# A change to a kernel

A Trainium2 kernel in raw Bass. Each change is traced through the code before it is run; then its result is given, and at the end why.

## The inputs

From the reference program:

~~~python
kernel_name = 'mk_conv_preact_d2_conv_nhwc64_85dc10'
_drawn_inputs = setup_inputs
def setup_inputs(seed: int = 0):
    np.random.seed(seed)
    _w = jnp.asarray
    def _rec_inputs():
        import jax
        import jax.numpy as jnp
        _gk = jax.random.key(seed)
        x = -0.000125 + 0.9999 * jax.random.normal(jax.random.fold_in(_gk, 1), (8, 256, 256, 64), jnp.float32)
        return x
    x = _rec_inputs()
    def _L0_conv_setup():
        import jax, jax.numpy as jnp
        import numpy as np
        MODES = 16
        DIMS = 2
        WIDTH = 64
        key = jax.random.key(seed)
        k1, k2, k3, k4 = jax.random.split(key, 4)
        scale = 1.0 / (np.sqrt(2.0) * WIDTH * WIDTH)
        bound = np.sqrt(1.0 / WIDTH)
        x = jax.random.normal(k1, (8, 256, 256, WIDTH), dtype=jnp.float32)
        conv = scale * jax.random.normal(k2, (2, MODES, MODES, WIDTH, WIDTH), dtype=jnp.float32)
        skip_kernel = jax.random.uniform(k3, (WIDTH, WIDTH), minval=-bound, maxval=bound, dtype=jnp.float32)
        skip_bias = jax.random.uniform(k4, (WIDTH,), minval=-bound, maxval=bound, dtype=jnp.float32)
        return {'x': x, 'conv': conv, 'skip_kernel': skip_kernel, 'skip_bias': skip_bias}
    _L0_conv_all = _L0_conv_setup()
    _L0_conv_in = {k: v for k, v in _L0_conv_all.items() if k in ('conv', 'skip_kernel', 'skip_bias', )}
    del _L0_conv_all
    def _L1_conv_setup():
        import jax, jax.numpy as jnp
        import numpy as np
        def _complex_matmul_2d(a, w):
            wr, wi = (w[..., 0], w[..., 1])
            ar, ai = (jnp.real(a), jnp.imag(a))
            out_r = jnp.einsum('bixy,ioxy->boxy', ar, wr) - jnp.einsum('bixy,ioxy->boxy', ai, wi)
            out_i = jnp.einsum('bixy,ioxy->boxy', ai, wr) + jnp.einsum('bixy,ioxy->boxy', ar, wi)
            return out_r + 1j * out_i
        key = jax.random.key(seed)
        ks = jax.random.split(key, 5)
        B, M, N, C, NM = (16, 256, 256, 64, 32)
        x = jax.random.normal(ks[0], (B, M, N, C), dtype=jnp.float32)
        fw_scale = 1.0 / (C * C) ** 0.5 * 0.5
        fw1 = jax.random.normal(ks[1], (C, C, NM, NM, 2), dtype=jnp.float32) * fw_scale
        fw2 = jax.random.normal(ks[2], (C, C, NM, NM, 2), dtype=jnp.float32) * fw_scale
        W = jax.random.normal(ks[3], (C, C), dtype=jnp.float32) * (1.0 / C ** 0.5)
        b = jnp.zeros((C,), dtype=jnp.float32)
        return {'x': x, 'fw1': fw1, 'fw2': fw2, 'W': W, 'b': b}
    _L1_conv_all = _L1_conv_setup()
    _L1_conv_in = {k: v for k, v in _L1_conv_all.items() if k in ('fw1', 'fw2', 'W', 'b', )}
    del _L1_conv_all
    return {
        "x": x,
        "L0_conv_conv": _L0_conv_in["conv"],
        "L0_conv_skip_kernel": _L0_conv_in["skip_kernel"],
        "L0_conv_skip_bias": _L0_conv_in["skip_bias"],
        "L1_conv_fw1": _L1_conv_in["fw1"],
        "L1_conv_fw2": _L1_conv_in["fw2"],
        "L1_conv_W": _L1_conv_in["W"],
        "L1_conv_b": _L1_conv_in["b"],
    }
def setup_inputs(seed=0):
    import zlib
    import numpy as np
    out = dict(_drawn_inputs(seed))
    spreads = {'L1_conv_b': (0.0, 0.1)}
    factors = {'L0_conv_conv': 200.0, 'L1_conv_fw1': 200.0, 'L1_conv_fw2': 200.0, 'L1_conv_W': 200.0}
    for name, (base, spread) in spreads.items():
        noise = np.random.default_rng([zlib.crc32(name.encode()), seed]).standard_normal(out[name].shape)
        drawn = base * np.exp(spread * noise) if base else spread * noise
        out[name] = jnp.asarray(drawn.astype(out[name].dtype))
    for name, factor in factors.items():
        out[name] = (out[name] * factor).astype(out[name].dtype)
    return out
~~~

## The kernel

This version passes the check below. Parts that the changes do not touch are left out, as marked.

~~~python
from contextlib import ExitStack
import numpy as np
import concourse.bass as bass
from concourse import mybir
F32 = mybir.dt.float32
F16 = mybir.dt.float16
ALU = mybir.AluOpType
ACT = mybir.ActivationFunctionType
AX = mybir.AxisListType
N = 256
C = 64
P = 128
HALVES = N // P
K0 = 16
K1 = 32
EPS = 1e-5
CW = 16
SLOTS = 4
# ... lines 19 to 22 left out
class Memory:
    def __init__(self, nc):
        self.nc, self.stack = nc, ExitStack()
    def sb(self, name, shape, dt=F32):
        return self.stack.enter_context(self.nc.sbuf_tensor(name, shape, dt))
    def ps(self, name, shape, dt=F32):
        return self.stack.enter_context(self.nc.psum_tensor(name, shape, dt))
    def sem(self, name):
        return self.stack.enter_context(self.nc.semaphore(name))
# ... lines 32 to 37 left out
        landed = m.sem("constants_landed")
        with nc.Block() as block:
            @block.sync
            def _(sp):
                for dst, src in pairs:
                    sp.dma_start(dst, src).then_inc(landed, 16)
                sp.wait_ge(landed, 16 * len(pairs))
def pass_1(nc, B, x, modes_x, gram, rows_dft, cols_dft):
    with Memory(nc) as m:
        stage = [m.sb(f"stage{s}", [P, CW, C]) for s in range(SLOTS)]
        parts = [m.sb(f"parts{i}", [P, HALVES, P, 2 * C], F16) for i in range(2)]
        rows = m.sb("rows", [P, HALVES, 2, 2, K1, C], F16)
# ... lines 50 to 53 left out
        landed = [m.sem(f"chunk_landed{s}") for s in range(SLOTS)]
# ... lines 55 to 65 left out
        block = m.stack.enter_context(nc.Block())
        @block.sync
        def _(sp):
            with sp.Fori(0, B) as b:
                for wh in range(HALVES):
                    for k in range(CPH):
                        hh, w0 = divmod(k * CW, P)
                        c = wh * CPH + k
                        sp.wait_ge(split_done, b * (2 * CPH) + c + 1)
                        sp.dma_start(
                            stage[c % SLOTS][:, :, :],
                            x[bass.ds(b, 1), hh * P:(hh + 1) * P, wh * P + w0:wh * P + w0 + CW, :]
                            .rearrange("o h w c -> h (o w) c"),
                        ).then_inc(landed[c % SLOTS], 16)
# ... lines 80 to 202 left out
def norm_0(nc, B, gram, apply, modes_x, planes_d, x1_modes, w):
    MODES = K0 * K0
    MC = 64
    MB = 32
    xm = x1_modes
    with Memory(nc) as m:
        products = m.sb("products", [P, B, C])
        scratch = m.sb("scratch", [P, B, C])
# ... lines 211 to 219 left out
        weights = [m.sb(f"weights{i}", [P, MC, C]) for i in range(2)]
        S = m.sb("S", [C, B, 2, K0, K0])
        S_weighted = m.sb("S_weighted", [C, B, 2, K0, K0])
        S_real = m.sb("S_real", [C, B, 2, K0, K0])
# ... lines 224 to 230 stand in the diff
        ps_apply = [m.ps(f"ps_apply{i}", [P, 512]) for i in range(2)]
        ps_plane = [m.ps(f"ps_plane{i}", [P, 3, C]) for i in range(2)]
# ... lines 233 to 249 left out
        AGA_ready = m.sem("AGA_ready")
# ... lines 251 to 256 stand in the diff
        x1_ready = m.sem("x1_ready")
        x1_copied = m.sem("x1_copied")
        chain = m.sem("vector_chain")
        block = m.stack.enter_context(nc.Block())
        BANKS = MODES // MB
        @block.sync
        def _(sp):
            for b in range(B):
                for d in range(2):
                    sp.dma_start(xm[d * C:(d + 1) * C, b, :, :, :], modes_x[b]).then_inc(modes_landed, 16)
            for k in range(MODES // MC):
                if k >= 2:
                    sp.wait_ge(mix_ready, (k - 1) * MC // MB)
                for r in range(2):
                    sp.dma_start(
                        weights[k % 2][r * C:(r + 1) * C, :, :],
                        w["conv"][r].rearrange("x y i o -> i (x y) o")[:, k * MC:(k + 1) * MC, :],
# ... lines 274 to 303 stand in the diff
                act.wait_ge(var_ready, n + 1)
                nc.scalar.activation(std[0:P >> n, :], var[0:P >> n, :], ACT.Sqrt).then_inc(std_ready, 1)
                if n == 1:
                    break
                for t in range(4 * B):
                    b, q = divmod(t, 4)
                    act.wait_ge(U_ready, t + 1)
                    nc.scalar.activation(xm[0:C, b, :, :, :].rearrange("c x r y -> c (x r y)")[:, q * 512:(q + 1) * 512],
                                         ps_apply[t % 2][0:C, :], ACT.Copy).then_inc(U_taken, 1)
# ... lines 313 to 321 stand in the diff
            def step(ins):
# ... lines 323 to 422 left out
        def _(pe):
# ... lines 424 to 462 left out
            pe.wait_ge(S_ready, 1)
# ... lines 464 to 470 stand in the diff
                last.then_inc(plane_ready, 1)
# ... lines 472 to 474 left out
def mixing_1(nc, B, x1_modes, fw, mixed):
    KC = 2
    SL = 2
    MG = K1 // 4
    R = 2 * 2 * B
    with Memory(nc) as m:
        weights = [m.sb(f"fw{i}", [P, C, KC, 2 * K1]) for i in range(SL)]
        blocks = [m.sb(f"blocks{i}", [P, 2, B, 2, K1]) for i in range(2)]
        out = [m.sb(f"mix_out{i}", [P, MG, 2 * C]) for i in range(2)]
        zeros = m.sb("mix_zeros", [2 * B, K1 * 2 * C])
        ps = [[m.ps(f"mix_ps{i}{h}", [P, MG // 2, 2 * C]) for h in range(2)] for i in range(2)]
        landed = [m.sem(f"fw_landed{i}") for i in range(SL)]
        zeroed = m.sem("zeroed")
        zeros_stored = m.sem("mix_zeros_stored")
        placed = m.sem("placed")
        ready = m.sem("mix1_ready")
        taken_low = m.sem("mix1_taken_low")
# ... lines 492 to 521 stand in the diff
                                              x1_modes[rows, :, bass.ds(t * TURN + i, 1), :, :]
                                              .rearrange("p b o r y -> p b (o r y)")).then_inc(placed, 1)
# ... lines 524 to 534 stand in the diff
                    for h in range(2):
                        for j in range(4):
                            for g in range(h * MG // 2, (h + 1) * MG // 2):
                                y = MG * j + g
# ... lines 539 to 545 stand in the diff
            return [slice(32 * j, 32 * j + R) for j in range(4)] if R < 32 else [slice(0, P)]
        @block.scalar
        def _(act):
            act.sem_inc(taken_low, 2)
            for i in range(2):
                act.sem_inc(stored[i], 1)
# ... lines 552 to 558 stand in the diff
                    last.then_inc(taken_low, 1)
# ... lines 560 to 572 stand in the diff
        def _(dve):
            dve.sem_inc(taken_high, 2)
# ... lines 575 to 596 stand in the diff
        landed = [m.sem(f"raw_landed{i}") for i in range(2)]
        combined = m.sem("combined")
        summed = m.sem("summed")
# ... lines 600 to 657 stand in the diff
                b, s = divmod(n, STEPS)
                if s == 0:
                    pe.wait_ge(summed, 2 * (b + 1))
# ... lines 661 to 669 stand in the diff
                if n + 1 < B * STEPS:
                    turn(n + 1)
                pe.wait_ge(turn_taken, n + 1)
# ... lines 673 to 712 stand in the diff
ROWS = ROWS_1 + 2 * K0 - 1
AGAIN = ROWS
R0 = ROWS - ROWS_1
TILE_0 = 3 * R0 - 1
WB = 128
BLOCKS = N // WB
COPIES = 4
W2 = 32
UW = 8
UNITS = W2 // UW
CHUNKS = HALVES * N // W2
U = CHUNKS * UNITS
UB = U // BLOCKS
X_SLOTS = 4
# ... lines 727 to 737 stand in the diff
        tile_0 = [m.sb(f"tile_0{t}", [TILE_0, WB, C], F16) for t in range(BLOCKS)]
        x_in = [m.sb(f"x_in{i}", [P, W2, C]) for i in range(X_SLOTS)]
        turned = [m.sb(f"x_turned{i}", [P, 2, UW // 2, P], F16) for i in range(2)]
        relu = [m.sb(f"relu{i}", [P, UW, C]) for i in range(2)]
        y_out = [m.sb(f"y_out{i}", [P, W2, C]) for i in range(Y_SLOTS)]
        ps_col = [m.ps(f"ps_col{i}", [P, GC, WB]) for i in range(2)]
# ... lines 744 to 753 stand in the diff
        tiles_filled = m.sem("tiles_filled")
        x_landed = [m.sem(f"x_landed{i}") for i in range(X_SLOTS)]
        turn_ready = m.sem("x_turn_ready")
# ... lines 757 to 762 left out
        y_stored = [m.sem(f"y_stored{i}") for i in range(Y_SLOTS)]
# ... lines 764 to 786 stand in the diff
        def _(sp):
            def load(b, ch):
                wq, hh = chunk_at(ch)
                sp.wait_ge(turn_ready, (b * CHUNKS + ch + 1) * UNITS)
# ... lines 791 to 796 stand in the diff
                for dst, src in ((low[AGAIN:], high[SIN_1:ROWS_1]), (zero[0:R0], high[COS_0:ROWS]),
                                 (zero[R0:2 * R0], low[COS_0:ROWS]), (zero[2 * R0:], high[COS_0 + 1:ROWS])):
                    sp.dma_start(dst, src).then_inc(tiles_filled, 16)
            def image(b, last):
                for ch in range(CHUNKS):
                    wq, hh = chunk_at(ch)
                    sp.wait_ge(y_done, b * U + (ch + 1) * UNITS + 2)
                    sp.dma_start(y[bass.ds(b, 1), hh * P:(hh + 1) * P, wq * W2:(wq + 1) * W2, :]
                                 .rearrange("o h w c -> h (o w) c"),
                                 y_out[ch % Y_SLOTS][:, :, :]).then_inc(y_stored[ch % Y_SLOTS], 16)
                    if ch + X_SLOTS < CHUNKS:
# ... lines 808 to 819 stand in the diff
            with sp.Fori(0, B - 1) as b:
                image(b, False)
# ... lines 822 to 848 stand in the diff
                                     scale=1 / 16).then_inc(col_high, 1)
            def split(b, u):
                act.wait_ge(turn_ready, b * U + u + 1 + X_SLOTS * UNITS)
                act.wait_ge(y_ready, b * U + u + 1)
                nc.scalar.activation(turned[u % 2][:, 0, :, :], ps_turn[u % 2][:, :, :], ACT.Copy).then_inc(turn_high, 1)
            def image(b, last):
                for u in range(U):
# ... lines 856 to 861 left out
                    nc.scalar.activation(relu[u % 2][:, :, :], ps_wave[u % 2][:, :, :], ACT.Relu,
                                         scale=1 / 16).then_inc(relu_ready, 1)
                    if group_of(u):
                        ahead, t, g = group_of(u)
                        if not ahead:
# ... lines 867 to 884 stand in the diff
            with act.Fori(0, B - 1) as b:
                image(b, False)
# ... lines 887 to 900 stand in the diff
                                               scalar=1 / 16, in1=columns_of(high_tile[t], g)[0:ROWS],
                                               op0=ALU.mult, op1=ALU.subtract).then_inc(col_taken, 1)
            def split(b, u):
                dve.wait_ge(turn_high, b * U + u + 1)
                v = turned[u % 2]
                nc.vector.tensor_tensor(v[:, 1, :, :], ps_turn[u % 2][:, :, :], v[:, 0, :, :],
                                        ALU.subtract).then_inc(turn_split, 1)
            def image(b, last):
                for u in range(U):
# ... lines 910 to 913 left out
                    ch, j = divmod(u, UNITS)
# ... lines 915 to 920 left out
                    if j == 0:
                        dve.wait_ge(y_stored[ch % Y_SLOTS], b * (16 * CHUNKS // Y_SLOTS) + 16 * (ch // Y_SLOTS) + 1)
                    dve.wait_ge(relu_ready, b * U + u + 3)
                    dve.wait_ge(y_ready, b * U + u + 3)
                    nc.vector.scalar_tensor_tensor(out=y_out[ch % Y_SLOTS][:, j * UW:(j + 1) * UW, :]
                                                   .rearrange("p w c -> p (w c)"),
# ... lines 927 to 936 stand in the diff
            with dve.Fori(0, B - 1) as b:
                image(b, False)
# ... lines 939 to 945 stand in the diff
                ch, j = divmod(u, UNITS)
                if j == 0:
                    pe.wait_ge(x_landed[ch % X_SLOTS], 16 * (b * (CHUNKS // X_SLOTS) + ch // X_SLOTS + 1))
                pe.wait_ge(turn_split, b * U + u + 1)
                for k in range(UW // 2):
                    at = j * UW + 2 * k
                    last = nc.tensor.transpose(ps_turn[u % 2][:, k, :], x_in[ch % X_SLOTS][:, at:at + 2, :]
                                               .rearrange("p w c -> p (w c)"), w["eye"][:, :])
                last.then_inc(turn_ready, 1)
# ... lines 955 to 968 stand in the diff
                    wq, hh = chunk_at(ch)
                    t = u // UB
                    w0 = wq * W2 + j * UW - t * WB
                    high, low, zero = (v[t][:, w0:w0 + UW, :] for v in (high_tile, low_tile, tile_0))
# ... lines 973 to 1005 left out
def dft_constants():
# ... lines 1007 to 1027 left out
    rows = parts(np.concatenate([np.cos(a), -np.sin(a[1:])], 0))
    high, low = rows[:, :, 0], rows[:, :, 1]
# ... lines 1030 to 1033 left out
    high, low = (np.concatenate([v[:K0], v[SIN_1:SIN_1 + K0 - 1]], 0) for v in (high, low))
    t["waves_h0"] = np.concatenate([high, high, low[1:]], 0)
    t["eye_16"] = np.eye(P, dtype=np.float16)
    eye = np.eye(P, dtype=np.float32)
# ... lines 1038 to 1045 left out
def prepare(nc, w):
    with Memory(nc) as m:
        done = m.sem("prepared")
        block = m.stack.enter_context(nc.Block())
        @block.vector
# ... lines 1051 to 1057 stand in the diff
                                        ALU.add).then_inc(done, 1)
            dve.wait_ge(done, 5)
            nc.vector.tensor_scalar(project[re, 1, im], project[re, 0, re], -1.0, None, ALU.mult).then_inc(done, 1)
# ... lines 1061 to 1069 stand in the diff
        for name, shape in (("skip", [P, C]), ("W", [P, C]), ("project", [P, 2, 2 * C]), ("skip_bias", [C, 1]),
# ... lines 1071 to 1078 left out
        apply = m.sb("apply", [P, B, 2, P], F16)
# ... lines 1080 to 1097 left out
    def take(name, a, kind="ExternalInput"):
        a = np.ascontiguousarray(a)
        arrays[name] = a
        return nc.dram_tensor(name, a.shape, mybir.dt.from_np(a.dtype), kind=kind).ap()
# ... lines 1102 to 1106 left out
~~~

## The check

Each version is built for the chip and then run in the instruction-level simulator with its race detector on. The run must end, and the outputs must be finite and agree with the reference within bounds. A version can fail by a data race, a semaphore race, a deadlock, NaN or inf, wrong values, a read of memory that it has not written, or a refusal by the build. The simulator fills memory that was never written with NaN and refuses most reads of bytes that still belong to an earlier tile.

## Change 1, to the kernel above

~~~diff
--- before.py
+++ after.py
@@ -224,7 +224,8 @@
         cross = m.sb("cross", [C, 2, K0, K0])
         cross_sum = m.sb("cross_sum", [C, B])
         planes = [m.sb(f"planes{i}", [P, 3, C]) for i in range(2)]
-        zeros = m.sb("zeros", [ROWS - COS_0, (K1 - K0) * C])
+        plane_parts = [m.sb(f"plane_parts{i}", [P, 3, 2, C], F16) for i in range(2)]
+        zeros = m.sb("zeros", [K1 - K0, 4, (ROWS - COS_0) * C], F16)
         ps_products = m.ps("ps_products", [P, 512])
         ps_small = m.ps("ps_small", [P, 512])
         ps_mix = [m.ps(f"ps_mix{i}", [P, 512]) for i in range(2)]
@@ -251,6 +252,7 @@
         square_ready = m.sem("square_ready")
         plane_ready = m.sem("plane_ready")
         plane_taken = m.sem("plane_taken")
+        plane_split = m.sem("norm_plane_split")
         plane_stored = [m.sem(f"plane_stored{i}") for i in range(2)]
         zeroed = m.sem("plane_zeroed")
         zeros_stored = m.sem("zeros_stored")
@@ -274,30 +276,36 @@
                     ).then_inc(weights_landed[k % 2], 16)
             for n in range(2 * B):
                 b, q = divmod(n, 2)
-                sp.wait_ge(plane_taken, n + 1)
+                sp.wait_ge(plane_split, n + 1)
                 x0 = q * K0 // 2
+                first = 1 if q == 0 else 0
                 for g in range(2):
-                    sp.dma_start(planes_d[b, g, COS_0 + x0:COS_0 + x0 + K0 // 2, 0:K0, :],
-                                 planes[n % 2][:, g, :]).then_inc(plane_stored[n % 2], 16)
-                    first = 1 if q == 0 else 0
-                    sp.dma_start(planes_d[b, g, SIN_0 + x0 + first - 1:SIN_0 + x0 + K0 // 2 - 1, 0:K0, :],
-                                 planes[n % 2][first * K0:, g + 1, :]).then_inc(plane_stored[n % 2], 16)
+                    for part in range(2):
+                        rows = planes_d[b, part, g].rearrange("y k c -> k y c")
+                        sp.dma_start(rows[COS_0 + x0:COS_0 + x0 + K0 // 2, 0:K0, :],
+                                     plane_parts[n % 2][:, g, part, :]).then_inc(plane_stored[n % 2], 16)
+                        sp.dma_start(rows[SIN_0 + x0 + first - 1:SIN_0 + x0 + K0 // 2 - 1, 0:K0, :],
+                                     plane_parts[n % 2][first * K0:, g + 1, part, :]).then_inc(plane_stored[n % 2], 16)
             for i in range(2):
-                sp.wait_ge(plane_stored[i], 64 * B)
+                sp.wait_ge(plane_stored[i], 128 * B)
             sp.wait_ge(x1_ready, 1)
             sp.dma_start(xm[C:2 * C, :, :, :, :], xm[0:C, :, :, :, :]).then_inc(x1_copied, 16)
             sp.wait_ge(x1_copied, 16)
         @block.gpsimd
         def _(pool):
-            nc.gpsimd.memset(zeros[:, :], 0.0).then_inc(zeroed, 1)
+            nc.gpsimd.memset(zeros[:, :, :], 0.0).then_inc(zeroed, 1)
             for d, other in ((slice(0, C), slice(C, P)), (slice(C, P), slice(0, C))):
-                nc.gpsimd.memset(apply[d, :, :, other], 0.0)
-            pool.wait_ge(zeroed, 1)
+                nc.gpsimd.memset(apply[d, :, :, other], 0.0).then_inc(zeroed, 1)
+            pool.wait_ge(zeroed, 3)
             for b in range(B):
-                for g in range(2):
-                    pool.dma_start(planes_d[b, g, COS_0:ROWS, K0:K1, :].rearrange("k y c -> k (y c)"),
-                                   zeros[:, :]).then_inc(zeros_stored, 16)
-            pool.wait_ge(zeros_stored, 16 * 2 * B)
+                pool.dma_start(planes_d[b, :, :, K0:K1, COS_0:ROWS, :].rearrange("q g y k c -> y (q g) (k c)"),
+                               zeros[:, :, :]).then_inc(zeros_stored, 16)
+            for t in range(2 * B):
+                pool.wait_ge(plane_taken, 2 * (t + 1))
+                v = plane_parts[t % 2]
+                nc.gpsimd.tensor_tensor(v[:, :, 1, :], planes[t % 2][:, :, :], v[:, :, 0, :],
+                                        ALU.subtract).then_inc(plane_split, 1)
+            pool.wait_ge(zeros_stored, 16 * B)
         @block.scalar
         def _(act):
             for n in range(2):
@@ -313,9 +321,10 @@
                 for t in range(2 * B):
                     act.wait_ge(plane_ready, t + 1)
                     if t >= 2:
-                        act.wait_ge(plane_stored[t % 2], 64 * (t // 2))
-                    nc.scalar.activation(planes[t % 2][:, :, :], ps_plane[t % 2][:, :, :],
-                                         ACT.Copy).then_inc(plane_taken, 1)
+                        act.wait_ge(plane_stored[t % 2], 128 * (t // 2))
+                        act.wait_ge(plane_split, t - 1)
+                    for dst in (plane_parts[t % 2][:, :, 0, :], planes[t % 2][:, :, :]):
+                        nc.scalar.activation(dst, ps_plane[t % 2][:, :, :], ACT.Copy).then_inc(plane_taken, 1)
         @block.vector
         def _(dve):
             count = [0]
@@ -464,7 +473,7 @@
             for t in range(2 * B):
                 b, q = divmod(t, 2)
                 if t >= 2:
-                    pe.wait_ge(plane_taken, t - 1)
+                    pe.wait_ge(plane_taken, 2 * (t - 1))
                 for plane, (r, eye) in enumerate(((0, "eye"), (1, "eye"), (0, "minus_eye"))):
                     src = S[:, b, r, q * (K0 // 2):(q + 1) * (K0 // 2), :].rearrange("c x y -> c (x y)")
                     last = nc.tensor.matmul(ps_plane[t % 2][:, plane, :], src, w[eye][0:C, 0:C], start=True, stop=True)
@@ -492,30 +501,31 @@
         taken_high = m.sem("mix1_taken_high")
         stored = [m.sem(f"mix1_stored{i}") for i in range(2)]
         block = m.stack.enter_context(nc.Block())
-        TURN = SL * KC
+        TURN = 8
+        AHEAD = SL * KC
         @block.sync
         def _(sp):
             with sp.Fori(0, K1 // TURN) as t:
-                for i in range(SL):
-                    at = sp.snap((t * SL + i) * (KC * 2 * K1))
+                for i in range(TURN // KC):
+                    at = sp.snap((t * (TURN // KC) + i) * (KC * 2 * K1))
                     sp.wait_ge(ready, t * TURN + (i + 1) * KC)
                     for f in range(2):
-                        sp.dma_start(weights[i][f * C:(f + 1) * C, :, :, :].rearrange("i o x y -> i o (x y)"),
+                        sp.dma_start(weights[i % SL][f * C:(f + 1) * C, :, :, :].rearrange("i o x y -> i o (x y)"),
                                      fw[f].rearrange("i o x y r -> i o (x y r)")
                                      [:, :, bass.ds(at, KC * 2 * K1)],
-                                     ).then_inc(landed[i], 16)
+                                     ).then_inc(landed[i % SL], 16)
         @block.gpsimd
         def _(pool):
             for i in range(2):
                 nc.gpsimd.memset(blocks[i][:, :, :, :, :], 0.0).then_inc(zeroed, 1)
             nc.gpsimd.memset(zeros[:, :], 0.0).then_inc(zeroed, 1)
             pool.wait_ge(zeroed, 3)
-            for f, k in ((0, K1), (1, 0)):
-                pool.dma_start(mixed[f, :, :, k, :, :].rearrange("b r y w -> (b r) (y w)"),
-                               zeros[:, :]).then_inc(zeros_stored, 16)
+            for f, x in ((0, K1 // TURN), (1, 0)):
+                pool.dma_start(mixed[f, :, :, x, :, 0, :].rearrange("b r y w -> (b r) y w"),
+                               zeros[:, :].rearrange("p (y w) -> p y w", w=2 * C)).then_inc(zeros_stored, 16)
             with pool.Fori(0, K1 // TURN) as t:
                 for i in range(TURN):
-                    pool.wait_ge(ready, t * TURN + i + 1 + TURN - 2)
+                    pool.wait_ge(ready, t * TURN + i + 1 + AHEAD - 2)
                     for f in range(2):
                         rows = slice(f * C, (f + 1) * C)
                         nc.gpsimd.tensor_copy(blocks[i % 2][rows, f, :, :, :].rearrange("p b r y -> p b (r y)"),
@@ -524,11 +534,12 @@
             pool.wait_ge(zeros_stored, 32)
         @block.tensor
         def _(pe):
-            pe.sem_inc(ready, TURN)
+            pe.sem_inc(ready, AHEAD)
             with pe.Fori(0, K1 // TURN) as t:
                 for i in range(TURN):
                     if i % KC == 0:
-                        pe.wait_ge(landed[i // KC], 32 * (t + 1))
+                        chunk = i // KC
+                        pe.wait_ge(landed[chunk % SL], 32 * (t * (TURN // AHEAD) + chunk // SL + 1))
                     pe.wait_ge(placed, 2 * (t * TURN + i + 1))
                     pe.wait_ge(taken_low, t * TURN + i + 1)
                     pe.wait_ge(taken_high, t * TURN + i + 1)
@@ -539,7 +550,7 @@
                                 last = nc.tensor.matmul(
                                     ps[i % 2][h][32 * j:32 * j + R, g % (MG // 2), :],
                                     blocks[i % 2][:, :, :, :, y].rearrange("p f b r -> p (f b r)"),
-                                    weights[i // KC][:, :, i % KC, 2 * y:2 * y + 2],
+                                    weights[i // KC % SL][:, :, i % KC, 2 * y:2 * y + 2],
                                     start=True, stop=True, tile_position=(0, 32 * j))
                     last.then_inc(ready, 1)
         def quadrants():
@@ -552,7 +563,7 @@
             with act.Fori(0, K1 // TURN) as t:
                 for i in range(TURN):
                     x = t * TURN + i
-                    act.wait_ge(ready, x + 1 + TURN)
+                    act.wait_ge(ready, x + 1 + AHEAD)
                     act.wait_ge(stored[i % 2], t * (128 * TURN // 2) + 128 * (i // 2) + 1)
                     for rows in quadrants():
                         last = nc.scalar.activation(out[i % 2][rows, 0:MG // 2, :], ps[i % 2][0][rows, :, :], ACT.Copy)
@@ -560,13 +571,13 @@
                     act.wait_ge(taken_low, x + 3)
                     act.wait_ge(taken_high, x + 3)
                     for f in range(2):
-                        k = x if f == 0 else K1 - x
+                        k, q = (t, i) if f == 0 else (K1 // TURN - (i > 0) - t, -i % TURN)
                         for j in range(4):
                             act.dma_start(
-                                mixed[f].rearrange("b r k y w -> (b r) k (y w)")
-                                [:, bass.ds(k, 1), j * MG * 2 * C:(j + 1) * MG * 2 * C].rearrange("p o w -> p (o w)"),
-                                out[i % 2][32 * j + f * R // 2:32 * j + (f + 1) * R // 2, :, :]
-                                .rearrange("p g w -> p (g w)")).then_inc(stored[i % 2], 16)
+                                mixed[f].rearrange("b r x y q w -> (b r) x y q w")
+                                [:, bass.ds(k, 1), j * MG:(j + 1) * MG, q, :].rearrange("p o y w -> p (o y) w"),
+                                out[i % 2][32 * j + f * R // 2:32 * j + (f + 1) * R // 2, :, :],
+                                ).then_inc(stored[i % 2], 16)
             for i in range(2):
                 act.wait_ge(stored[i], 128 * (K1 // 2) + 1)
         @block.vector
@@ -575,22 +586,24 @@
             with dve.Fori(0, K1 // TURN) as t:
                 for i in range(TURN):
                     x = t * TURN + i
-                    dve.wait_ge(ready, x + 1 + TURN)
+                    dve.wait_ge(ready, x + 1 + AHEAD)
                     dve.wait_ge(stored[i % 2], t * (128 * TURN // 2) + 128 * (i // 2) + 1)
                     for rows in quadrants():
                         last = nc.vector.tensor_copy(out[i % 2][rows, MG // 2:, :], ps[i % 2][1][rows, :, :])
                     last.then_inc(taken_high, 1)
+PROJECT_SCALE = 1.0 / (N * float(np.sqrt(np.float32(N * (N // 2 + 1)))))
 def project_1(nc, B, mixed, planes_d, w):
     Q = K1 // 4 + 1
     STEP = 3
     STEPS = 2 * Q // STEP
-    SCALE = 1.0 / (N * float(np.sqrt(np.float32(N * (N // 2 + 1)))))
+    LOADS = 4
+    STORES = 11
     with Memory(nc) as m:
         raw = [m.sb(f"raw{i}", [P, 2, 2, Q, C, 2]) for i in range(2)]
         T = [m.sb(f"T{f}", [P, Q, 2, C]) for f in range(2)]
-        GH = m.sb("GH", [P, Q, 2, 2, C])
+        GH = [m.sb(f"GH{i}", [P, Q, 2, 2, C]) for i in range(2)]
         turned = [m.sb(f"turned{i}", [P, STEP, P]) for i in range(2)]
-        out = [m.sb(f"project_out{i}", [P, Q, 2, 2, C]) for i in range(2)]
+        out = [m.sb(f"project_out{i}", [P, 2, 2, 2, Q, C], F16) for i in range(2)]
         ps_turn = [m.ps(f"ps_turn{i}", [P, STEP, P]) for i in range(2)]
         ps_out = [m.ps(f"ps_out{i}", [P, STEP, 2, C]) for i in range(4)]
         cleared = m.sem("raw_cleared")
@@ -600,58 +613,86 @@
         turn_ready = m.sem("turn_ready")
         turn_taken = m.sem("turn_taken")
         out_ready = m.sem("out_ready")
+        out_high = m.sem("out_high")
         out_taken = m.sem("out_taken")
-        biased = m.sem("biased")
         stored = [m.sem(f"planes_stored{i}") for i in range(2)]
         block = m.stack.enter_context(nc.Block())
+        def out_slots(b, s):
+            h, q = divmod(s * STEP, Q)
+            return [out[b % 2][:, h, part, :, q:q + STEP, :] for part in range(2)]
         @block.sync
         def _(sp):
+            def load(b):
+                v = raw[b % 2]
+                for f in range(2):
+                    src = mixed[f, b].rearrange("r x y q w -> (x y) r (q w)")
+                    sp.dma_start(v[:, f, :, 0:Q - 1, :, :].rearrange("p r k o w -> p r (k o w)"),
+                                 src[0:P]).then_inc(landed[b % 2], 16)
+                    sp.dma_start(v[0:K1, f, :, Q - 1, :, :].rearrange("p r o w -> p r (o w)"),
+                                 src[P:, :, 0:2 * C]).then_inc(landed[b % 2], 16)
+            for b in range(min(B, 2)):
+                sp.wait_ge(cleared, b + 1)
+                load(b)
             for b in range(B):
-                if b < 2:
-                    sp.wait_ge(cleared, b + 1)
-                else:
-                    sp.wait_ge(combined, 4 * (b - 1))
-                for f in range(2):
-                    for r in range(2):
-                        src = mixed[f, b, r]
-                        sp.dma_start(
-                            raw[b % 2][:, f, r, 0:Q - 1, :, :].rearrange("p k o w -> p k (o w)"),
-                            src[0:K1].rearrange("(k x) y w -> (x y) k w", x=4)).then_inc(landed[b % 2], 16)
-                        sp.dma_start(
-                            raw[b % 2][0:K1, f, r, Q - 1, :, :].rearrange("p o w -> p (o w)"),
-                            src[K1]).then_inc(landed[b % 2], 16)
+                sp.wait_ge(out_taken, (b + 1) * STEPS)
+                v = out[b % 2]
+                dst = planes_d[b].rearrange("q g y k c -> y (q g) (k c)")
+                PX = (Q - 1) * C
+                G, H = (v[:, h, :, :, :, :].rearrange("p q g k c -> p (q g) (k c)") for h in range(2))
+                stores = [
+                    (dst[:, :, K1 * C:SIN_1 * C], G[0:K1, :, PX:]),
+                    (dst[:, :, SIN_1 * C:SIN_1 * C + PX - C], H[0:K1, :, C:PX]),
+                    (dst[:, :, (ROWS_1 - 1) * C:ROWS_1 * C], H[0:K1, :, PX:])]
+                for g in range(4):
+                    stores.append((dst[:, g, 0:4 * PX].rearrange("y (x k) -> x y k", x=4), G[:, g, 0:PX]))
+                    stores.append((dst[:, g, SIN_1 * C + PX - C:SIN_1 * C + 4 * PX - C]
+                                   .rearrange("y (x k) -> x y k", x=3), H[K1:, g, 0:PX]))
+                for rows, src in stores:
+                    sp.dma_start(rows, src).then_inc(stored[b % 2], 16)
+                if b + 2 < B:
+                    load(b + 2)
+            for i in range(min(B, 2)):
+                sp.wait_ge(stored[i], 16 * STORES * ((B - i + 1) // 2))
         @block.vector
         def _(dve):
+            def combine(b):
+                dve.wait_ge(landed[b % 2], 16 * LOADS * (b // 2 + 1))
+                v = raw[b % 2]
+                if b >= 1:
+                    dve.wait_ge(summed, 2 * b)
+                for f in range(2):
+                    nc.vector.tensor_tensor(T[f][:, :, 0, :], v[:, f, 0, :, :, 0], v[:, f, 1, :, :, 1],
+                                            ALU.subtract).then_inc(combined, 1)
+                    nc.vector.tensor_tensor(T[f][:, :, 1, :], v[:, f, 0, :, :, 1], v[:, f, 1, :, :, 0],
+                                            ALU.add).then_inc(combined, 1)
+            def add_up(b):
+                dve.wait_ge(combined, 4 * (b + 1))
+                if b >= 2:
+                    dve.wait_ge(turn_ready, (b - 1) * STEPS)
+                for h, op in enumerate((ALU.add, ALU.subtract)):
+                    nc.vector.tensor_tensor(GH[b % 2][:, :, h, :, :].rearrange("p q r c -> p q (r c)"),
+                                            T[0][:, :, :, :].rearrange("p q r c -> p q (r c)"),
+                                            T[1][:, :, :, :].rearrange("p q r c -> p q (r c)"), op).then_inc(summed, 1)
             for i in range(2):
                 nc.vector.memset(raw[i][:, :, :, Q - 1, :, :].rearrange("p f r o w -> p (f r) (o w)"),
                                  0.0).then_inc(cleared, 1)
             dve.wait_ge(cleared, 2)
+            combine(0)
+            add_up(0)
             for b in range(B):
-                dve.wait_ge(landed[b % 2], 128 * (b // 2 + 1))
-                v = raw[b % 2]
-                for f in range(2):
-                    if b >= 1:
-                        dve.wait_ge(summed, 2 * b)
-                    nc.vector.tensor_tensor(T[f][:, :, 0, :], v[:, f, 0, :, :, 0], v[:, f, 1, :, :, 1],
-                                            ALU.subtract).then_inc(combined, 1)
-                    nc.vector.tensor_tensor(T[f][:, :, 1, :], v[:, f, 0, :, :, 1], v[:, f, 1, :, :, 0],
-                                            ALU.add).then_inc(combined, 1)
-                dve.wait_ge(combined, 4 * (b + 1))
-                if b >= 1:
-                    dve.wait_ge(turn_ready, b * STEPS)
-                for h, op in enumerate((ALU.add, ALU.subtract)):
-                    nc.vector.tensor_tensor(GH[:, :, h, :, :].rearrange("p q r c -> p q (r c)"),
-                                            T[0][:, :, :, :].rearrange("p q r c -> p q (r c)"),
-                                            T[1][:, :, :, :].rearrange("p q r c -> p q (r c)"), op).then_inc(summed, 1)
                 for s in range(STEPS):
                     n = b * STEPS + s
-                    dve.wait_ge(turn_ready, n + 1)
-                    if n >= 2:
-                        dve.wait_ge(out_ready, n - 1)
-                    nc.vector.tensor_copy(turned[n % 2][:, :, :], ps_turn[n % 2][:, :, :]).then_inc(turn_taken, 1)
-                dve.wait_ge(out_taken, b * STEPS + 1)
-                at = out[b % 2][0:1, 0, 0, 0, :]
-                nc.vector.tensor_tensor(at, at, w["bias_n"][0:1, :], ALU.add).then_inc(biased, 1)
+                    dve.wait_ge(out_high, n + 1)
+                    high, low = out_slots(b, s)
+                    for g in range(2):
+                        last = nc.vector.scalar_tensor_tensor(out=low[:, g], in0=ps_out[n % 4][:, :, g, :],
+                                                              scalar=PROJECT_SCALE, in1=high[:, g], op0=ALU.mult,
+                                                              op1=ALU.subtract)
+                    last.then_inc(out_taken, 1)
+                    if s == 0 and b + 1 < B:
+                        combine(b + 1)
+                    if s == 1 and b + 1 < B:
+                        add_up(b + 1)
         @block.tensor
         def _(pe):
             def turn(n):
@@ -661,9 +702,9 @@
                 if n >= 2:
                     pe.wait_ge(turn_taken, n - 1)
                 for j in range(STEP):
-                    q, h = divmod(s * STEP + j, 2)
-                    last = nc.tensor.transpose(ps_turn[n % 2][:, j, :], GH[:, q, h, :, :].rearrange("p r c -> p (r c)"),
-                                               w["eye"][:, :])
+                    h, q = divmod(s * STEP + j, Q)
+                    last = nc.tensor.transpose(ps_turn[n % 2][:, j, :],
+                                               GH[b % 2][:, q, h, :, :].rearrange("p r c -> p (r c)"), w["eye"][:, :])
                 last.then_inc(turn_ready, 1)
             turn(0)
             for n in range(B * STEPS):
@@ -673,40 +714,31 @@
                 if n >= 4:
                     pe.wait_ge(out_taken, n - 3)
                 for j in range(STEP):
-                    h = (n % STEPS * STEP + j) % 2
+                    h = (n % STEPS * STEP + j) // Q
+                    first = n % STEPS == 0 and j == 0
                     last = nc.tensor.matmul(ps_out[n % 4][:, j, :, :].rearrange("p a c -> p (a c)"),
-                                            turned[n % 2][:, j, :], w["project"][:, h, :], start=True, stop=True)
+                                            turned[n % 2][:, j, :], w["project"][:, h, :], start=True, stop=not first)
+                    if first:
+                        nc.tensor.matmul(ps_out[n % 4][:, 0, 0, :], w["eye"][0:1, :], w["bias_n"][0:1, :],
+                                         start=False, stop=True)
                 last.then_inc(out_ready, 1)
         @block.scalar
         def _(act):
-            for b in range(B):
-                if b >= 2:
-                    act.wait_ge(stored[b % 2], 160 * (b // 2))
-                for s in range(STEPS):
-                    n = b * STEPS + s
-                    act.wait_ge(out_ready, n + 1)
-                    nc.scalar.activation(out[b % 2][:, :, :, :, :].rearrange("p q h g c -> p (q h) (g c)")
-                                         [:, s * STEP:(s + 1) * STEP, :],
-                                         ps_out[n % 4][:, :, :, :].rearrange("p j g c -> p j (g c)"),
-                                         ACT.Copy, scale=SCALE).then_inc(out_taken, 1)
-        @block.gpsimd
-        def _(pool):
-            for b in range(B):
-                pool.wait_ge(biased, b + 1)
-                pool.wait_ge(out_taken, (b + 1) * STEPS)
-                v = out[b % 2]
-                for g in range(2):
-                    dst = planes_d[b, g]
-                    for rows, src in (
-                        (dst[0:K1].rearrange("(k x) y c -> (x y) k c", x=4), v[:, 0:Q - 1, 0, g, :]),
-                        (dst[K1], v[0:K1, Q - 1, 0, g, :]),
-                        (dst[SIN_1:SIN_1 + 3].rearrange("x y c -> (x y) c"), v[K1:P, 0, 1, g, :]),
-                        (dst[SIN_1 + 3:SIN_1 + K1 - 1].rearrange("(k x) y c -> (x y) k c", x=4), v[:, 1:Q - 1, 1, g, :]),
-                        (dst[SIN_1 + K1 - 1], v[0:K1, Q - 1, 1, g, :]),
-                    ):
-                        pool.dma_start(rows, src).then_inc(stored[b % 2], 16)
-            for i in range(min(B, 2)):
-                pool.wait_ge(stored[i], 160 * ((B - i + 1) // 2))
+            def take_turn(n):
+                act.wait_ge(turn_ready, n + 1)
+                if n >= 2:
+                    act.wait_ge(out_ready, n - 1)
+                nc.scalar.activation(turned[n % 2][:, :, :], ps_turn[n % 2][:, :, :], ACT.Copy).then_inc(turn_taken, 1)
+            take_turn(0)
+            for n in range(B * STEPS):
+                b, s = divmod(n, STEPS)
+                if n + 1 < B * STEPS:
+                    take_turn(n + 1)
+                if b >= 2 and s == 0:
+                    act.wait_ge(stored[b % 2], 16 * STORES * (b // 2))
+                act.wait_ge(out_ready, n + 1)
+                nc.scalar.activation(out_slots(b, s)[0], ps_out[n % 4][:, :, :, :].rearrange("p j g c -> p g j c"),
+                                     ACT.Copy, scale=PROJECT_SCALE).then_inc(out_high, 1)
 COS_1, SIN_1 = 0, K1 + 1
 ROWS_1 = 2 * K1 + 1
 COS_0, SIN_0 = ROWS_1, ROWS_1 + K0
@@ -727,11 +759,8 @@
 Y_SLOTS = 2
 GC = 4
 GROUPS_2 = C // GC
-D_ROWS = 16
-D_CHUNKS = P // D_ROWS
 def pass_2(nc, B, x, y, apply, planes, w):
     with Memory(nc) as m:
-        stage = [m.sb(f"plane_stage{i}", [P, D_ROWS, C]) for i in range(2)]
         D = m.sb("plane_parts", [P, P, C], F16)
         high_tile = [m.sb(f"high_tile{t}", [P, WB, C], F16) for t in range(BLOCKS)]
         low_tile = [m.sb(f"low_tile{t}", [P, WB, C], F16) for t in range(BLOCKS)]
@@ -744,10 +773,7 @@
         ps_turn = [m.ps(f"ps_xt{i}", [P, UW // 2, P]) for i in range(2)]
         ps_y = [m.ps(f"ps_y{i}", [P, UW, C]) for i in range(2)]
         ps_wave = [m.ps(f"ps_wave{i}", [P, UW, C]) for i in range(2)]
-        plane_landed = [m.sem(f"plane_landed{i}") for i in range(2)]
-        plane_high = m.sem("plane_high")
-        plane_split = m.sem("plane_split")
-        planes_used = m.sem("planes_used")
+        planes_landed = m.sem("planes_landed")
         col_ready = m.sem("col_ready")
         col_high = m.sem("col_high")
         col_taken = m.sem("col_taken")
@@ -764,23 +790,9 @@
         block = m.stack.enter_context(nc.Block())
         def chunk_at(ch):
             return ch // HALVES, ch % HALVES
-        PLANES_AT, PLANES_EVERY = GROUPS_2, 2
-        NEXT_AT = UB + 4
-        FILL_AT, FILL_NEXT_AT = (GROUPS_2 - 1) // UNITS, (NEXT_AT + GROUPS_2 - 1) // UNITS
         def group_of(u):
-            if u < GROUPS_2:
-                return False, 1, u
-            if 0 <= u - NEXT_AT < GROUPS_2:
-                return True, 0, u - NEXT_AT
-            return None
-        def plane_of(u):
-            n, r = divmod(u - PLANES_AT, PLANES_EVERY)
-            return n if r == 0 and 0 <= n < D_CHUNKS else None
-        def load_of(u):
-            if u in (PLANES_AT - 8, PLANES_AT - 7):
-                return u - (PLANES_AT - 8)
-            n = plane_of(u - 1)
-            return n + 2 if n is not None and n + 2 < D_CHUNKS else None
+            t, g = divmod(u, UB)
+            return (t == 1, 1 - t, g) if g < GROUPS_2 else None
         def group_number(b, t, g):
             return (b * BLOCKS + t) * GROUPS_2 + g
         @block.sync
@@ -791,6 +803,10 @@
                 sp.dma_start(x_in[ch % X_SLOTS][:, :, :],
                              x[bass.ds(b, 1), hh * P:(hh + 1) * P, wq * W2:(wq + 1) * W2, :]
                              .rearrange("o h w c -> h (o w) c")).then_inc(x_landed[ch % X_SLOTS], 16)
+            def load_planes(b):
+                v = planes[bass.ds(b, 1)].rearrange("o q g y k c -> (o q g y) k c")
+                sp.dma_start(D[:, 0:ROWS, :], v).then_inc(planes_landed, 16)
+                sp.dma_start(D[:, AGAIN:, :], v[:, COS_1 + 1:SIN_1, :]).then_inc(planes_landed, 16)
             def fill_tiles(b, t):
                 sp.wait_ge(col_taken, group_number(b, t, GROUPS_2 - 1) + 3)
                 high, low, zero = high_tile[t], low_tile[t], tile_0[t]
@@ -808,12 +824,15 @@
                         load(b, ch + X_SLOTS)
                     elif not last:
                         load(b + 1, ch + X_SLOTS - CHUNKS)
-                    if ch == FILL_AT:
+                    if (ch + 1) * UNITS == GROUPS_2:
                         fill_tiles(b, 1)
-                    elif ch == FILL_NEXT_AT and not last:
+                        if not last:
+                            load_planes(b + 1)
+                    if (ch + 1) * UNITS == UB + GROUPS_2 and not last:
                         fill_tiles(b + 1, 0)
             for i in range(Y_SLOTS):
                 sp.sem_inc(y_stored[i], 1)
+            load_planes(0)
             for n in range(X_SLOTS):
                 load(0, n)
             fill_tiles(0, 0)
@@ -822,27 +841,10 @@
             image(B - 1, True)
             for i in range(Y_SLOTS):
                 sp.wait_ge(y_stored[i], 16 * B * CHUNKS // Y_SLOTS + 1)
-        def plane_slot(n):
-            return stage[n % 2][:, :, :], D[:, n * D_ROWS:(n + 1) * D_ROWS, :]
         def columns_of(v, g):
             return v[:, :, g * GC:(g + 1) * GC].rearrange("p w c -> p c w")
         @block.scalar
         def _(act):
-            def load_planes(b, n):
-                act.wait_ge(plane_split, D_CHUNKS * b + n + 1)
-                r = n * D_ROWS if n * D_ROWS < AGAIN else n * D_ROWS - AGAIN + COS_1 + 1
-                for part in range(2):
-                    for g in range(2):
-                        q = part * 2 + g
-                        act.dma_start(stage[n % 2][q * K1:(q + 1) * K1, :, :],
-                                      planes[bass.ds(b, 1), g, r:r + D_ROWS, :, :].rearrange("o k y c -> y (o k) c"),
-                                      ).then_inc(plane_landed[n % 2], 16)
-            def plane(b, n):
-                act.wait_ge(plane_landed[n % 2], 64 * (b * (D_CHUNKS // 2) + n // 2 + 1))
-                if n == 0:
-                    act.wait_ge(planes_used, b + 1)
-                src, dst = plane_slot(n)
-                nc.scalar.activation(dst, src, ACT.Copy).then_inc(plane_high, 1)
             def columns(b, t, g):
                 act.wait_ge(col_ready, group_number(b, t, g) + 1)
                 nc.scalar.activation(columns_of(high_tile[t], g), ps_col[g % 2][:, :, :], ACT.Copy,
@@ -867,18 +869,7 @@
                             columns(b, t, g)
                         elif not last:
                             columns(b + 1, t, g)
-                    if not last:
-                        if plane_of(u) is not None:
-                            plane(b + 1, plane_of(u))
-                        if load_of(u) is not None:
-                            load_planes(b + 1, load_of(u))
             act.sem_inc(relu_ready, 2)
-            for n in range(2):
-                load_planes(0, n)
-            for n in range(D_CHUNKS):
-                plane(0, n)
-                if n + 2 < D_CHUNKS:
-                    load_planes(0, n + 2)
             for g in range(GROUPS_2):
                 columns(0, 0, g)
             split(0, 0)
@@ -887,14 +878,9 @@
             image(B - 1, True)
         @block.vector
         def _(dve):
-            dve.sem_inc(plane_split, 2)
             dve.sem_inc(col_taken, 2)
             dve.sem_inc(turn_split, 2)
             dve.sem_inc(y_done, 2)
-            def plane(b, n):
-                dve.wait_ge(plane_high, D_CHUNKS * b + n + 1)
-                src, dst = plane_slot(n)
-                nc.vector.tensor_tensor(dst[C:P], src[C:P], dst[C:P], ALU.subtract).then_inc(plane_split, 1)
             def columns(b, t, g):
                 dve.wait_ge(col_high, group_number(b, t, g) + 1)
                 nc.vector.scalar_tensor_tensor(out=columns_of(low_tile[t], g)[0:ROWS], in0=ps_col[g % 2][0:ROWS, :, :],
@@ -927,10 +913,6 @@
                                                    in0=ps_y[u % 2][:, :, :].rearrange("p w c -> p (w c)"), scalar=1 / 16,
                                                    in1=relu[u % 2][:, :, :].rearrange("p w c -> p (w c)"),
                                                    op0=ALU.mult, op1=ALU.add).then_inc(y_done, 1)
-                    if plane_of(u) is not None and not last:
-                        plane(b + 1, plane_of(u))
-            for n in range(D_CHUNKS):
-                plane(0, n)
             for g in range(GROUPS_2):
                 columns(0, 0, g)
             split(0, 0)
@@ -939,7 +921,6 @@
             image(B - 1, True)
         @block.tensor
         def _(pe):
-            pe.sem_inc(planes_used, 1)
             pe.sem_inc(turn_ready, X_SLOTS * UNITS)
             pe.sem_inc(y_ready, 2)
             def turn(b, u):
@@ -955,14 +936,12 @@
             def columns(b, t, g):
                 pe.wait_ge(col_taken, group_number(b, t, g) + 1)
                 if (t, g) == (0, 0):
-                    pe.wait_ge(plane_split, D_CHUNKS * (b + 1) + 2)
+                    pe.wait_ge(planes_landed, 32 * (b + 1))
                 for c in range(GC):
                     for q in range(2):
                         last = nc.tensor.matmul(ps_col[g % 2][:, c, :], D[:, :, g * GC + c],
                                                 w["waves_w"][:, q, t * WB:(t + 1) * WB], start=(q == 0), stop=(q == 1))
                 last.then_inc(col_ready, 1)
-                if (t, g) == (BLOCKS - 1, GROUPS_2 - 1):
-                    pe.sem_inc(planes_used, 1)
             def image(b, last):
                 for u in range(U):
                     ch, j = divmod(u, UNITS)
@@ -1051,7 +1030,7 @@
         def _(dve):
             project, re, im = w["project"], slice(0, C), slice(C, 2 * C)
             nc.vector.memset(project[:, :, :], 0.0).then_inc(done, 1)
-            nc.vector.tensor_scalar(w["bias_n"][:, :], w["bias"][:, :], float(N), None, ALU.mult).then_inc(done, 1)
+            nc.vector.tensor_scalar(w["bias_n"][:, :], w["bias"][:, :], N / PROJECT_SCALE, None, ALU.mult).then_inc(done, 1)
             dve.wait_ge(done, 2)
             for h, rows, cols in ((0, re, re), (0, im, im), (1, im, re)):
                 nc.vector.tensor_tensor(project[rows, h, cols], w["W"][rows, :], w["eye"][rows, rows],
@@ -1061,9 +1040,9 @@
 def two_fourier_layers(nc, x, conv, skip_kernel, skip_bias, fw1, fw2, W, bias, y, tables):
     B = x.shape[0]
     scratch = {}
-    for name, shape in (("modes_x", (B, C, K1, 2, K1)), ("planes", (B, 2, ROWS, K1, C)),
-                        ("mixed", (2, B, 2, K1 + 1, K1, 2 * C))):
-        scratch[name] = nc.dram_tensor(name, shape, F32, kind="Internal").ap()
+    for name, shape, dt in (("modes_x", (B, C, K1, 2, K1), F32), ("planes", (B, 2, 2, K1, ROWS, C), F16),
+                            ("mixed", (2, B, 2, K1 // 8 + 1, K1, 8, 2 * C), F32)):
+        scratch[name] = nc.dram_tensor(name, shape, dt, kind="Internal").ap()
     with Memory(nc) as m:
         w = {name: m.sb(f"c_{name}", list(t.shape), t.dtype) for name, t in tables.items()}
         loads = [(w[name][:], tables[name]) for name in tables]
~~~

### Trace

1. Hunks in order.
 - norm_0: new `plane_parts` (F16), `zeros` reshaped to [16, 4, 1984] F16, new semaphore `plane_split`; stores, zero stores, scalar copies and the PE wait recounted.
 - mixing_1: `TURN` becomes 8 and `AHEAD` 4; weight slots use `i % SL`; `mixed` is indexed by x // 8 and x % 8.
 - project_1: two `GH` tiles, F16 `out` with high and low parts, the bias as a matmul, loads and stores both on sync, ps_turn copies moved to scalar.
 - pass_2: staging and splitting removed, `D` loaded directly, `group_of` shifted, `planes_landed` added.
 - prepare: `bias_n` scaled by `N / PROJECT_SCALE`. DRAM: new shapes for `planes` and `mixed`.

2. Constants: SIN_1=33, ROWS_1=COS_0=65, SIN_0=81, ROWS=AGAIN=96, B=8.

3. norm_0 handshake. Scalar writes `plane_parts[t % 2][:, :, 0, :]` and then `planes[t % 2]`, with one `plane_taken` each. Pool waits `2 * (t + 1)`, subtracts, and increments `plane_split`; sync waits `n + 1`. For t=2, scalar waits `plane_stored` ≥ 128 and `plane_split` ≥ 1. Each n stores 2·2·2 = 8 DMAs = 128, so that covers n=0, and the split wait covers Pool's read of `planes[0]`. PE at t=2 waits `plane_taken` ≥ 2, both reads of t=0. At t=15 scalar waits 128·7 and 14: 7 earlier odd planes, and t=13 split. The end wait 128·8 matches. Pool's operands are all in SBUF, and `ps_plane` is read only by scalar. The low part is value minus high, the same sign that pass_2 computed before.

4. norm_0 destinations. COS rows are 65..72 and 73..80. SIN with q=0 gives 81..87 from partitions 16.. (112 = 7·16); q=1 gives 88..95. Zeros fill y 16..31 on rows 65..95 for all four (part, g), 1984 = 31·64 elements, after `pool.wait_ge(zeroed, 3)`. The areas are disjoint and complete, and the final `zeros_stored` wait of 16·B fits one DMA per b.

5. Is there room? `zeros` grows from 4096 to 15872 bytes per partition and `plane_parts` adds 1536. The full total needs lines left out, so it cannot be formed. The printed tiles with x1_modes at 65536 bytes come to about 172 KB of the roughly 208 KiB that the Trainium skill's SBUF page gives as usable. That leaves a moderate margin for unseen tiles.

6. mixing_1 counters. `ready` starts at 4. Chunk c = 4t+i waits `2(c+1)`; chunk c−2 finishes its second matmul set when ready = 4+2(c−1) = 2c+2, equal. PE at t=0 waits landed 32, 32, 64, 64 for chunks 0..3; at t=3 the last is 32·(6+1+1) = 256 = 8 chunks ·32. Pool for x waits x+3, which means matmul x−2 is done. Scalar and vector wait x+5, which means matmul x is done. `stored`: 512 per turn and parity, plus 128 per pair; the end value 128·16+1 agrees.

7. mixed indexing. For f=1 the target is 32−8t−i. With i=0: (4−t, 0). With i=3, t=1: (2, 5), that is 21 = 32−11. The zeros go to (4, q=0) for f=0 and (0, 0) for f=1, exactly the two rows no store hits. Are slots (4, q=1..7) read unwritten? The loads take `src[0:P]` (x 0..3) and `src[P:, :, 0:2 * C]` (q=0 only), so no. Each store is [16, 8, 128] on both sides.

8. project_1 loads. Partition x_hi·32+y and free index q represent x=8·x_hi+q; index 8 holds x=32 on partitions 0..31, the rest cleared by memset. Four DMAs give `16 * LOADS` = 64. `load(b + 2)` overwrites `raw[b % 2]` after `out_taken` ≥ 6(b+1). The vector engine passed `wait_ge(combined, 4 * (b + 1))` before `add_up(b)`, which precedes those increments, so combine's reads are finished.

9. project_1 cycle check. At n=5 PE's `turn(6)` waits `summed` ≥ 4, from `add_up(1)` after s=1 of image 0; that needs `out_high` 2, reached without turn 6. Scalar's `take_turn(6)` blocks before its step 5, but vector needs only scalar's step 1 for `add_up(1)`. For b=1, `combine(2)` at s=0 needs `load(2)`, issued after `out_taken` ≥ 6, already past. `add_up(2)` waits `turn_ready` ≥ 6, the last PE read of `GH[0]` by image 0. No circle.

10. project_1 reuse. PE's ps_turn write waits `turn_taken` (line 661 on is left out; the printed `if n >= 2: pe.wait_ge(turn_taken, n - 1)` covers it). `turned[n % 2]` is rewritten after `out_ready` n−1, matmul n−2. `ps_out[n % 4]` is rewritten after `out_taken` n−3, the vector's read of n−4, itself after scalar's read through `out_high`. Scalar and vector can read PSUM at once, but of different `ps_out` tiles, since vector waits for scalar on the same one. Scalar's overwrite of `out` for b≥2 waits 176·(b//2), with 3+8 = 11 stores.

11. Does the bias matmul break the bank? At s=0, j=0 the first matmul has start=True, the bias one start=False directly after it on columns 0..63, whose bits are set, so it adds. `eye[0:1, :]` as a one-row stationary operand touches partition 0 only: x=0, y=0, h=0, g=0, the former bias place. Next, j=1 has start=True in the same bank. The Trainium skill's PSUM page says that clears bits, not data, and the earlier group adds nothing after that. Columns 64..127 get no stop=True, but that page says the last-matmul flag has no observable effect on the chip. The scaling N/S·b·S gives N·b; 1.2e7·0.1 is safe in fp32.

12. project_1 stores. Row 32 comes from G's last slot. Rows 33..39 come from H partitions 0..31, q 1..7; row 64 from H's last slot. Rows 0..31 come from [4, 32, 512]; rows 40..63 start at 33·64+448 = 2560 = 40·64, 1536 long, from 96 partitions. Rows 0..64 are all covered. `out_slots` starts at 0, 3, 6 in each h, so no group of three crosses 9.

13. pass_2 `D`. Partition (part, g, y) equals the old `q * K1` layout; rows 96..127 are rows 1..32. `load_planes(b + 1)` at ch=3 follows `fill_tiles(b, 1)`, whose `col_taken` wait covers group (b,1,15), the last reader of `D` for image b. PE then waits 32·(b+2) at u=32. Two DMAs of 16 each must both finish, and the next load cannot add before PE has used this one. No cycle: sync at ch=3 needs only units up to 15 and their columns.

14. `group_of` now starts next-image tile 0 at u=32 instead of 36. Can it overwrite `high_tile[0]` in use? Waves use `t = u // UB`, so tile 0 is last read at u=31, in a PE iteration before the column matmuls of u=32; scalar writes after `col_ready`. The Trainium skill states matmuls complete in program order, so the reads are over. `fill_tiles(b + 1, 0)` at ch=11 waits for the column of u=47, matching the shift. The column calls on vector and PE are left out; the printed pattern on scalar uses `group_of`.

15. Weighing. No fault is found. The riskiest new access is the DMA into `D` for the next image, closed by `sp.wait_ge(col_taken, group_number(b, t, GROUPS_2 - 1) + 3)` in `fill_tiles(b, 1)`. What remains is the unseen norm_0 space and the builder's view of the reshaped DMA patterns. The forecast is a pass.

Verdict before the run: it passes the check (chance of passing: 79 in 100).

### Result

The version passed the check.

## Why change 1 passed

A near version failed with a data race:

~~~text
RaceCondition: Serialization hazard (Pool instruction with Q7 core 0 writing SBUF partitions 64-79 then Pool instruction with Q7 core 4 writing SBUF partitions 64-79): the earlier instruction is Pool instruction #7 and engine Pool is only synchronized with Pool instructions through #5 when the current instruction issues; two Q7 cores both reading, or both writing, the same 16 SBUF partitions at the same time can corrupt data and hang the Pool engine (seen on trn2 hardware). Make the Pool engine wait for the earlier instruction's completion before it issues the current one.
Earlier instruction:
[cut]
~~~

From that version to this one:

~~~diff
--- before.py
+++ after.py
@@ -296,6 +296,6 @@
             nc.gpsimd.memset(zeros[:, :, :], 0.0).then_inc(zeroed, 1)
             for d, other in ((slice(0, C), slice(C, P)), (slice(C, P), slice(0, C))):
-                nc.gpsimd.memset(apply[d, :, :, other], 0.0)
-            pool.wait_ge(zeroed, 1)
+                nc.gpsimd.memset(apply[d, :, :, other], 0.0).then_inc(zeroed, 1)
+            pool.wait_ge(zeroed, 3)
             for b in range(B):
                 pool.dma_start(planes_d[b, :, :, K0:K1, COS_0:ROWS, :].rearrange("q g y k c -> y (q g) (k c)"),
~~~

The change could most easily have broken where Pool gains a compute instruction after its memsets. In `apply[d, :, :, other]` with `d = slice(C, P)`, the operand starts at partition 64, so Q7 core 0 writes 64-79. The new `nc.gpsimd.tensor_tensor(v[:, :, 1, :], ...)` starts at partition 0, so core 4 writes 64-79. `.then_inc(zeroed, 1)` on both `apply` memsets and `pool.wait_ge(zeroed, 3)` make Pool wait for all three memsets before it issues the subtraction.

The near version lacks the increments and waits only for 1. Its message names core 0 and then core 4, both writing 64-79, with Pool synchronized through #5 and the earlier instruction at #7. The numbering fits three consecutive memsets: #5 for `zeros`, #6 and #7 for `apply`. The message does not name the source lines, so the pair is likely the second `apply` memset and the first subtraction. For the first subtraction, `plane_taken` comes from scalar and says nothing about those memsets.

The kernel before the change also left the `apply` memsets unwaited; there, Pool's printed block in `norm_0` had only DMAs after them, no compute.

The deciding rule is the message's: Pool must wait when two Q7 cores both write the same 16 partitions. The Trainium skill's GPSIMD page agrees that consecutive Pool instructions are no barrier between cores. No run on a chip is shown.

The trace in hindsight. The forecast was right, but no step tested the real risk. Step 3 checked the subtraction's semaphores and memory, and step 4 cited `pool.wait_ge(zeroed, 3)` only for the zero stores; neither asked which Q7 cores write which partitions.

Step 15's "riskiest new access is the DMA into `D`" misplaces the risk: the near version broke at Pool's memset and subtraction.

Step 5's "about 172 KB" for the printed tiles omits the printed `apply`, 8·2·128·2 = 4,096 bytes; 172,576 becomes 176,672. The build's pass settles its space doubt and step 15's doubt about the DMA patterns. Steps 5 and 14 rested partly on left-out lines; step 10 wrongly calls line 661 on left out, since those lines stand in the diff. The other recounted numbers hold.

To carry over. When a change adds a Pool compute instruction after earlier Pool memsets, count the Q7 cores from each operand's start partition; where different cores write the same 16 partitions, check that Pool waits for the completion of every such memset.
